# A change to a kernel

A Trainium2 kernel in raw Bass. Each change is traced through the code before it is run; then its result is given, and at the end why.

## The inputs

From the reference program:

~~~python
kernel_name = 'mk_recurrent_d1_jaxref_r8_dd72ae'
_drawn_inputs = setup_inputs
def setup_inputs(seed: int=0):
    np.random.seed(seed)
    _w = jnp.asarray
    def _L0_attn_setup():
        import jax, jax.numpy as jnp
        import numpy as np
        DIM = 512
        N_HEADS = 32
        HEAD_DIM = DIM // N_HEADS
        key = jax.random.key(seed)
        k0, k1, k2, k3, k4 = jax.random.split(key, 5)
        B, T = (2, 256)
        x = jax.random.normal(k0, (B, T, DIM), dtype=jnp.float32)
        s = 1.0 / np.sqrt(DIM)
        wq = jax.random.normal(k1, (DIM, DIM), dtype=jnp.float32) * s
        wk = jax.random.normal(k2, (DIM, HEAD_DIM), dtype=jnp.float32) * s
        wv = jax.random.normal(k3, (DIM, HEAD_DIM), dtype=jnp.float32) * s
        wo = jax.random.normal(k4, (DIM, DIM), dtype=jnp.float32) * s
        return {'x': x, 'wq': wq, 'wk': wk, 'wv': wv, 'wo': wo}
    _L0_attn_in = _L0_attn_setup()
    def _L0_ffn_setup():
        import jax, jax.numpy as jnp
        import numpy as np
        DIM = 512
        HID = 1376
        R = 16
        SCALING = 32.0 / 16.0
        def _lora_linear(x, w, a, b):
            base = jnp.einsum('bsd,od->bso', x, w)
            low = jnp.einsum('bsr,or->bso', jnp.einsum('bsd,rd->bsr', x, a), b)
            return base + low * SCALING
        key = jax.random.key(seed)
        ks = jax.random.split(key, 10)
        s_in = 1.0 / np.sqrt(DIM)
        s_hid = 1.0 / np.sqrt(HID)
        return {'x': jax.random.normal(ks[0], (4, 256, DIM), jnp.float32), 'w1': jax.random.normal(ks[1], (HID, DIM), jnp.float32) * s_in, 'w3': jax.random.normal(ks[2], (HID, DIM), jnp.float32) * s_in, 'w2': jax.random.normal(ks[3], (DIM, HID), jnp.float32) * s_hid, 'lora_A1': jax.random.normal(ks[4], (R, DIM), jnp.float32) * s_in, 'lora_B1': jax.random.normal(ks[5], (HID, R), jnp.float32) * 0.02, 'lora_A3': jax.random.normal(ks[6], (R, DIM), jnp.float32) * s_in, 'lora_B3': jax.random.normal(ks[7], (HID, R), jnp.float32) * 0.02, 'lora_A2': jax.random.normal(ks[8], (R, HID), jnp.float32) * s_hid, 'lora_B2': jax.random.normal(ks[9], (DIM, R), jnp.float32) * 0.02}
    _L0_ffn_in = _L0_ffn_setup()
    _d = {'L0_attn_x': _L0_attn_in['x'], 'L0_attn_wq': _L0_attn_in['wq'], 'L0_attn_wk': _L0_attn_in['wk'], 'L0_attn_wv': _L0_attn_in['wv'], 'L0_attn_wo': _L0_attn_in['wo'], 'L0_ffn_w1': _L0_ffn_in['w1'], 'L0_ffn_w3': _L0_ffn_in['w3'], 'L0_ffn_w2': _L0_ffn_in['w2'], 'L0_ffn_lora_A1': _L0_ffn_in['lora_A1'], 'L0_ffn_lora_B1': _L0_ffn_in['lora_B1'], 'L0_ffn_lora_A3': _L0_ffn_in['lora_A3'], 'L0_ffn_lora_B3': _L0_ffn_in['lora_B3'], 'L0_ffn_lora_A2': _L0_ffn_in['lora_A2'], 'L0_ffn_lora_B2': _L0_ffn_in['lora_B2']}
    _x0 = _d['L0_attn_x']
    _d['L0_attn_x'] = jax.random.normal(jax.random.fold_in(jax.random.key(seed), 1), (4, 256, 512), dtype=_x0.dtype)
    del _x0
    return _d
def setup_inputs(seed=0):
    import zlib
    import numpy as np
    out = dict(_drawn_inputs(seed))
    spreads = {}
    factors = {'L0_ffn_lora_A1': 4.384,
     'L0_ffn_lora_B1': 4.384,
     'L0_ffn_lora_A3': 3.008,
     'L0_ffn_lora_B3': 3.193,
     'L0_ffn_lora_A2': 3.146,
     'L0_ffn_lora_B2': 3.193}
    for name, (base, spread) in spreads.items():
        noise = np.random.default_rng([zlib.crc32(name.encode()), seed]).standard_normal(out[name].shape)
        drawn = base * np.exp(spread * noise) if base else spread * noise
        out[name] = jnp.asarray(drawn.astype(out[name].dtype))
    for name, factor in factors.items():
        out[name] = (out[name] * factor).astype(out[name].dtype)
    return out
~~~

## The kernel

This version passes the check below. Parts that the changes do not touch are left out, as marked.

~~~python
from contextlib import ExitStack
import numpy as np
import concourse.bass as bass
from concourse import mybir
F32 = mybir.dt.float32
F32R = mybir.dt.float32r
ALU = mybir.AluOpType
ACT = mybir.ActivationFunctionType
AX = mybir.AxisListType
P = 128
BATCH, SEQ, DIM = 4, 256, 512
TOK = BATCH * SEQ
HALF = TOK // 2
HID, RANK = 1376, 16
HEADS, HDIM = 32, 16
DT = DIM // P
HT = -(-HID // P)
HLAST = HID - (HT - 1) * P
LORA_SCALE = 2.0
LN_EPS = 1e-5
SCORE_SCALE = float(HDIM) ** -0.5
NEG = -1.0e30
UNITS = BATCH * HEADS // 8
RAW_RING = 4
AUX0, AUX_RING = 4, 4
KV_ROWS = 6 * HDIM + HDIM
Q_DMAS = 12
M_DMAS = 4
LROWS = 3 * RANK
KROWS = 100
LEAD = 14
def hid_rows(t):
    return P if t < HT - 1 else HLAST
def unit(u):
    return u // 8, (u % 8) // 2, u % 2
def plan():
    steps = [("ln", 0), ("ln", 1), ("w", "wkv", 0), ("xt", 0), ("xt", 1), ("w", "wq", 0), ("ln", 2),
             ("xt", 2), ("xt", 3), ("ln", 3), ("kv", 0), ("q", 0), ("xt", 4), ("xt", 5),
             ("ba", "w1", 0), ("xt", 6), ("xt", 7), ("ba", "w3", 0), ("kv", 1), ("vt", 0), ("vt", 1)]
    def hidden(n):
        t, i = n // 16, n % 16
        ahead = {3: "w1", 7: "w3"}.get(i) if t + 1 < HT else None
        return [("ffn1", t, i)] + ([("ba", ahead, t + 1)] if ahead else [])
    for n in range(LEAD):
        steps += hidden(n)
    per_slot = -(-(16 * HT - LEAD) // (UNITS + 2))
    at = LEAD
    for s in range(UNITS + 2):
        for k in range(per_slot):
            if at < 16 * HT:
                steps += hidden(at)
                at += 1
            a, b, c = s, s - 1, s - 2
            if 0 <= c < UNITS:
                steps += {0: [("pv", c)], 3: [("olt", c)], 5: [("ot", c)]}.get(k, [])
            if a < UNITS:
                steps += {0: [("max", a, 0)], 1: [("max", a, 1)], 3: [("max", a, 2)],
                          4: [("max", a, 3)], 5: [("max", a, 4)], 6: [("max", a, 5)],
                          8: [("mrow", a)]}.get(k, [])
            if 0 <= b < UNITS:
                steps += {2: [("exp", b, 0)], 3: [("exp", b, 1)], 4: [("exp", b, 2)],
                          5: [("exp", b, 3)], 6: [("exp", b, 4)], 7: [("exp", b, 5)]}.get(k, [])
            if s % 2 == 0 and s // 2 + 1 < UNITS // 2:
                if k == 2 and s // 2 + 1 < 4:
                    steps.append(("w", "wq", s // 2 + 1))
                if k == 8:
                    steps.append(("q", s // 2 + 1))
            if s >= UNITS - 2 and k == 6:
                steps.append(("ba", "w2", s - UNITS + 2))
    for half in range(2):
        for k in range(HT):
            if half == 0 and k + 4 < HT:
                steps.append(("ba", "w2", k + 4))
            if half == 0 and k == 0:
                steps += [("gsplit", 0, 0), ("gsplit", 0, 1)]
            n = half * HT + k + 2
            if n < 2 * HT:
                steps.append(("gsplit", n // HT, n % HT))
            if half == 0 and k >= HT - 4:
                steps += [("w", "wo", k - HT + 4), ("osplit", 0, k - HT + 4)]
            if half == 1 and 1 <= k < 5:
                steps.append(("osplit", 1, k - 1))
            if half == 1 and 5 <= k < 9:
                steps.append(("wo", 1, k - 5))
            if half == 0 and k == 0:
                steps += [("ffn2", 0, 0, 0), ("ffn2", 0, 0, 1)]
            elif half == 0 and k == 1:
                steps += [("ffn2", 0, 1, 0), ("ffn2", 0, 1, 1), ("ffn2", 0, 0, 2), ("ffn2", 0, 0, 3),
                          ("ffn2", 0, 1, 2), ("ffn2", 0, 1, 3)]
            elif half == 0 or k < HT - 4:
                steps += [("ffn2", half, k, d) for d in range(DT)]
            elif k == HT - 1:
                for d in range(DT):
                    steps += [("ffn2", 1, kk, d) for kk in range(HT - 4, HT)]
                    steps.append(("fin", 1, d))
        if half == 0:
            steps += [("wo", 0, d) for d in range(DT)]
            steps += [("fin", 0, d) for d in range(DT)]
    return steps
AUX_JOBS = {"xt", "kv", "vt", "ba", "q", "max", "mrow", "exp", "pv", "olt", "ot", "wo"}
def number(steps, kinds):
    return {s: n for n, s in enumerate(s for s in steps if s[0] in kinds)}
def mixed_block_kernel(nc, x, xT, wq, wkv, wo, w1, w1_last, w3, w3_last, w2T,
                       first_in, second_in, consts, outT):
    steps = plan()
# ... lines 106 to 108 left out
    merged_no = number(steps, {"ba"})
    raw_steps = [s for s in steps if s[0] in ("w", "ba", "fin")]
    raw_no = {s: n for n, s in enumerate(raw_steps)}
    lora_at = {("kv", 0): 0, ("xt", 4): 1, ("ffn1", 0, 0): 2}
    with ExitStack() as ctx:
        def sb(name, shape, dt=F32):
            return ctx.enter_context(nc.sbuf_tensor(name, shape, dt))
        def sem(name):
            return ctx.enter_context(nc.semaphore(name))
        bank = [ctx.enter_context(nc.psum_tensor(f"bank{i}", [P, 512], F32)) for i in range(8)]
        ident = sb("ident", [P, P])
        mask = sb("mask", [P, 2 * P])
        sel = sb("sel", [P, 2])
        lora_b = sb("lora_b", [P, HID], F32R)
        lora_a = sb("lora_a", [P, DIM], F32R)
        lora_a2 = sb("lora_a2", [LROWS, HID], F32R)
        lora_b2 = sb("lora_b2", [LROWS, DIM], F32R)
# ... lines 126 to 135 left out
        kst = sb("kst", [P, 2, TOK], F32R)
        vext = sb("vext", [P, 8, 32])
        rowmax = sb("rowmax", [P, 2, 4, 2])
        mrow = sb("mrow", [16, SEQ])
        msplit = sb("msplit", [P, 2, 4, 4], F32R)
        p0 = sb("p0", [P, 2, 2, 2, SEQ])
# ... lines 142 to 145 left out
        oT = sb("oT", [P, 4, TOK])
# ... lines 147 to 151 left out
        const_in = sem("const_in")
        lora_in = [sem(f"lora_in{r}") for r in range(3)]
        x_in = [sem(f"x_in{h}") for h in range(4)]
        raw_in = [sem(f"raw_in{i}") for i in range(RAW_RING)]
        q_moved = [sem(f"q_moved{i}") for i in range(2)]
        y_out = [sem(f"y_out{i}") for i in range(4)]
        aux_filled = sem("aux_filled")
        k_ones = sem("k_ones")
        v_ones = sem("v_ones")
        warm_ready = sem("warm_ready")
        lora_hi = sem("lora_hi")
        lora_lo = sem("lora_lo")
        lora_ready = sem("lora_ready")
# ... lines 165 to 178 left out
        h_ready = sem("h_ready")
        tanh_done = sem("tanh_done")
        gate_done = sem("gate_done")
# ... lines 182 to 200 left out
        def x_tile(i):
            return g[:, 7 + i // 2, (i % 2) * 512:(i % 2) * 512 + 512]
        def xn_tile(i):
            return g[:, 3 + i // 2, (i % 2) * 512:(i % 2) * 512 + 512]
        kv_rows = g[0:KV_ROWS, 2, :]
        g_flat = g[:].rearrange("p t n -> p (t n)")
        p0_flat = p0[:].rearrange("p a e b q -> p (a e b q)")
        lora_first = [(lora_a[0:LROWS, :], g_flat[0:LROWS, HID:HID + DIM], 0),
                      (lora_a[64:64 + LROWS, :], g_flat[64:64 + LROWS, HID:HID + DIM], 1),
                      (lora_a2[:], p0_flat[0:LROWS, 0:HID], 2)]
        lora_second = [(lora_b[0:LROWS, :], g_flat[0:LROWS, 0:HID], 0),
                       (lora_b[64:64 + LROWS, :], g_flat[64:64 + LROWS, 0:HID], 1),
                       (lora_b2[:], p0_flat[0:LROWS, HID:HID + DIM], 2)]
        def wait_read(eng, step):
            kind, *at = step
            last_reader = {
                "xt": lambda i: (xlo_ready, i + 1),
                "kv": lambda half: (k_ready, half + 1),
                "vt": lambda half: (v_ready, half + 1),
                "ba": lambda name, i: (merged, merged_no[step] + 1),
                "q": lambda k: (q_lo, k + 1),
                "max": lambda u, k: (max_done, 6 * u + k + 1),
                "mrow": lambda u: (mrow_ready, u + 1),
                "exp": lambda u, k: (exp_done, 6 * u + k + 1),
                "pv": lambda u: (ol_ready, u + 1),
                "olt": lambda u: (on_ready, u + 1),
                "ot": lambda u: (oT_ready, u + 1),
                "wo": lambda half, d: (s_read, DT * half + d + 1),
            }
            eng.wait_ge(*last_reader[kind](*at))
        def wait_filled(eng, step):
            eng.wait_ge(aux_filled, aux_no[step] + 1)
        def aux(step):
            return bank[AUX0 + aux_no[step] % AUX_RING]
        def split_dst(step, part):
            _, name, i = step
            if name == "wkv":
                return wkv_s[:, part]
            if name == "wq":
                return wq_s[:, i, part, :]
            if name == "wo":
                return stack[part][:, i, :]
            if name == "w2":
                if i < 4:
                    return wq_s[0:hid_rows(i), i, part, :]
                j = i - 4
                return xsplit[0:hid_rows(i), part, j // 2, (j % 2) * 512:(j % 2) * 512 + 512]
            m = hid_rows(i)
            tile = w13[:, i % 2, 0 if name == "w1" else 1, part, :]
            return tile.rearrange("p (c m) -> p c m", c=DT)[:, :, 0:m]
        def split_src(step):
            kind, name, i = step
            if kind == "ba":
                tile = weff[:, merged_no[step] % 2, :]
            else:
                tile = raw[:, raw_no[step] % RAW_RING, :]
            if name == "wkv":
                return tile[:, 0:DT * KV_ROWS].rearrange("p (c m) -> p c m", c=DT)
            if name in ("wq", "wo"):
                return tile
            return cut(tile, name, i)
        def cut(tile, name, i):
            if name == "w2":
                return tile[0:hid_rows(i)]
            return tile.rearrange("p (c m) -> p c m", c=DT)[:, :, 0:hid_rows(i)]
        def g_entry(half, k, part):
            n = (half * HT + k) % 4
            return w13[0:hid_rows(k), (n // 2 + 1) % 2, n % 2, part, :]
        def g_src(half, k):
            return g[0:hid_rows(k), k, half * HALF:(half + 1) * HALF]
        def o_hi_tile(o):
            return kst[:, o // 2, (o % 2) * 512:(o % 2) * 512 + 512]
        def o_lo_tile(o):
            return qsplit[:, o // 2, o % 2, :]
        block = ctx.enter_context(nc.Block())
        @block.sync
        def _(sp):
            def load_x(h):
                for i in (2 * h, 2 * h + 1):
                    sp.dma_start(x_tile(i), x[i * P:(i + 1) * P, :]).then_inc(x_in[h], 16)
# ... lines 281 to 285 left out
            def load_raw(step):
                n = raw_no[step]
                if n >= RAW_RING:
                    old = raw_steps[n - RAW_RING]
                    if old[0] == "w":
                        sp.wait_ge(w_lo, split_no[old] + 1)
                    elif old[0] == "ba":
                        sp.wait_ge(merged, merged_no[old] + 1)
                    else:
                        sp.wait_ge(y_ready, old[1] * DT + old[2] + 1)
                kind, name, i = step
                tile = raw[:, n % RAW_RING, :]
                if kind == "fin":
                    half, d = name, i
                    src = xT[d * P:(d + 1) * P, half * HALF:(half + 1) * HALF]
                    dst = tile
                elif name == "wkv":
                    src, dst = wkv, tile[:, 0:DT * KV_ROWS]
                elif name == "wq":
                    src, dst = wq[i], tile
                elif name == "wo":
                    src, dst = wo[i * P:(i + 1) * P, :], tile
                elif name == "w2":
                    src, dst = w2T[i * P:i * P + hid_rows(i), :], tile[0:hid_rows(i)]
                else:
                    main, last = (w1, w1_last) if name == "w1" else (w3, w3_last)
                    if i < HT - 1:
                        src, dst = main[i], tile
                    else:
                        src, dst = last, cut(tile, name, i)
                sp.dma_start(dst, src).then_inc(raw_in[n % RAW_RING], 16)
            def move_queries(k):
                sp.wait_ge(q_lo, k + 1)
                if k >= 2:
                    wait_filled(sp, ("exp", 2 * (k - 2) + 1, 5))
                for blk, part in enumerate((0, 1, 0)):
                    for j in range(4):
                        sp.dma_start(stack[k % 2][32 * blk:32 * blk + 32, j, :].bitcast(F32),
                                     qsplit[32 * j:32 * j + 32, k % 2, part, :].bitcast(F32)
                                     ).then_inc(q_moved[k % 2], 16)
            def move_maxima(u):
                b2 = u % 2
                sp.wait_ge(mrow_ready, u + 1)
                for j in range(4):
                    sp.dma_start(stack[(u // 2) % 2][96:100, j, b2 * SEQ:(b2 + 1) * SEQ].bitcast(F32),
                                 mrow[4 * j:4 * j + 4, :]).then_inc(m_moved, 16)
            def load_lora(r):
                for factors, came in ((lora_second, second_in), (lora_first, first_in)):
                    dst = factors[r][1]
                    for n in range(3):
                        rows = slice(n * RANK, (n + 1) * RANK)
                        sp.dma_start(dst[rows, :], came[r]).then_inc(lora_in[r], 16)
            load_raw(raw_steps[0])
            load_x(2)
            load_raw(raw_steps[1])
            load_lora(0)
            load_x(3)
            load_raw(raw_steps[2])
            load_lora(1)
            load_raw(raw_steps[3])
            load_lora(2)
            for step in steps:
                if step in raw_no and raw_no[step] + RAW_RING < len(raw_steps):
# ... lines 349 to 353 left out
                if step[0] == "fin":
                    _, half, d = step
                    sp.wait_ge(y_ready, half * DT + d + 1)
                    sp.dma_start(outT[d * P:(d + 1) * P, half * HALF:(half + 1) * HALF],
                                 y[:, d, :]).then_inc(y_out[d], 16)
            for d in range(DT):
                sp.wait_ge(y_out[d], 32)
        @block.tensor
        def _(pe):
            def take_bank(step):
                n = aux_no[step]
                if n >= AUX_RING:
                    wait_read(pe, aux_steps[n - AUX_RING])
                return aux(step)
            def three_passes(out, w_parts, m_parts, start, stop):
                pe.matmul(out, w_parts[0], m_parts[0], start=start, stop=False)
                pe.matmul(out, w_parts[0], m_parts[1], start=False, stop=False)
                return pe.matmul(out, w_parts[1], m_parts[0], start=False, stop=stop)
            def x_parts(c, half):
                return [xsplit[:, part, c, half * HALF:(half + 1) * HALF] for part in (0, 1)]
            def xt(step):
                i = step[1]
                ps = take_bank(step)
                pe.wait_ge(xn_ready, i + 1)
                for c in range(DT):
                    mm = pe.transpose(ps[:, c * P:(c + 1) * P], xn_tile(i)[:, c * P:(c + 1) * P], ident[:])
                mm.then_inc(aux_filled, 1)
            def kv(step):
                half = step[1]
                ps = take_bank(step)
                pe.wait_ge(w_lo, split_no[("w", "wkv", 0)] + 1)
                pe.wait_ge(xlo_ready, 4 * (half + 1))
                for c in range(DT):
                    mm = three_passes(ps[0:KV_ROWS, :], [wkv_s[:, part, c, :] for part in (0, 1)],
                                      x_parts(c, half), c == 0, c == DT - 1)
                mm.then_inc(aux_filled, 1)
            def vt(step):
                half = step[1]
                ps = take_bank(step)
                pe.wait_ge(kv_copied, half + 1)
                for i in range(4):
                    t0 = half * HALF + i * P
                    mm = pe.transpose(ps[:, i * KV_ROWS:(i + 1) * KV_ROWS], kv_rows[:, t0:t0 + P],
                                      ident[0:KV_ROWS, 0:KV_ROWS])
                mm.then_inc(aux_filled, 1)
            def ba(step):
                _, name, i = step
                ps = take_bank(step)
                m = hid_rows(i)
                r = {"w1": 0, "w3": 1, "w2": 2}[name]
                first, second = lora_first[r][0], lora_second[r][0]
                if i == 0:
                    pe.wait_ge(lora_ready, r + 1)
                if name == "w2":
                    mm = pe.matmul(ps[0:m, :], first[:, i * P:i * P + m], second, start=True, stop=True)
                else:
# ... lines 410 to 413 left out
            def q(step):
                half, o, _ = unit(2 * step[1])
                ps = take_bank(step)
                pe.wait_ge(w_lo, split_no[("w", "wq", o)] + 1)
                for c in range(DT):
                    mm = three_passes(ps[:, :], [wq_s[:, o, part, c * P:(c + 1) * P] for part in (0, 1)],
                                      x_parts(c, half), c == 0, c == DT - 1)
                mm.then_inc(aux_filled, 1)
            def ffn1(step):
                _, t, i = step
                half, w, c = i // 8, (i // 4) % 2, i % 4
# ... lines 425 to 457 left out
            def max_rows(step):
                u = step[1]
                ps = take_bank(step)
                pe.wait_ge(m_ready, u + 1)
                for qt in range(2):
                    mm = pe.transpose(ps[0:16, qt * P:(qt + 1) * P],
                                      msplit[:, qt].rearrange("p j r -> p (j r)").bitcast(F32), ident[:])
                mm.then_inc(aux_filled, 1)
            def shifted_scores(step):
# ... lines 467 to 470 left out
                ps = take_bank(step)
                if k == 0:
                    pe.wait_ge(m_moved, 16 * M_DMAS * (u + 1))
                    if u == 0:
                        pe.wait_ge(k_ones, 3)
                if k < 2:
                    mm = pe.matmul(ps[:, :], kst[0:KROWS, k, kcol + P:kcol + 2 * P],
                                   st[0:KROWS, :, b2 * SEQ + P:b2 * SEQ + 2 * P], start=True, stop=True)
# ... lines 479 to 483 left out
                mm.then_inc(aux_filled, 1)
            def pv(step):
                u = step[1]
                half, o, b2 = unit(u)
# ... lines 488 to 499 left out
            def olt(step):
                u = step[1]
                ps = take_bank(step)
                pe.wait_ge(ol_ready, u + 1)
                for n in range(4):
                    mm = pe.transpose(ps[:, n * P:(n + 1) * P], ol[:, n * P:(n + 1) * P], ident[:])
                mm.then_inc(aux_filled, 1)
            def ot(step):
                u = step[1]
                ps = take_bank(step)
                pe.wait_ge(on_ready, u + 1)
                for qt in range(2):
                    mm = pe.transpose(ps[:, qt * P:(qt + 1) * P], on[:, qt, :], ident[:])
                mm.then_inc(aux_filled, 1)
# ... lines 514 to 531 left out
            def out_proj(step):
                _, half, d = step
                ps = take_bank(step)
                if d == 0:
                    pe.wait_ge(o_lo, 4 * (half + 1))
                    pe.wait_ge(w_lo, split_no[("w", "wo", 3)] + 1)
                for o in range(4):
                    mm = three_passes(ps[:, :], [stack[part][:, o, d * P:(d + 1) * P] for part in (0, 1)],
                                      [o_hi_tile(o), o_lo_tile(o)], o == 0, o == 3)
                mm.then_inc(aux_filled, 1)
# ... lines 542 to 549 left out
        def _(act):
            def split_weight(step):
# ... lines 552 to 561 left out
                if name == "w2" and i == 0:
                    wait_filled(act, ("q", UNITS // 2 - 1))
                if name == "w2" and i == 4:
                    act.wait_ge(h_ready, 4 * HT)
                if name == "wo" and i == 0:
                    wait_filled(act, ("exp", UNITS - 1, 5))
                nc.scalar.copy(split_dst(step, 0), split_src(step)).then_inc(w_hi, 1)
            def split_lora(r):
                act.wait_ge(lora_in[r], 96)
                nc.scalar.copy(lora_second[r][0], lora_second[r][1]).then_inc(lora_hi, 1)
                nc.scalar.copy(lora_first[r][0], lora_first[r][1]).then_inc(lora_hi, 1)
                act.wait_ge(lora_lo, 2 * r + 2)
                nc.scalar.copy(lora_second[r][0][0:RANK], lora_second[r][1][0:RANK]).then_inc(lora_ready, 1)
            act.wait_ge(warm_ready, 1)
            nc.scalar.activation(warm[:, 1:2], warm[:, 0:1], ACT.Sqrt)
            for step in steps:
                kind = step[0]
                if step in lora_at:
                    split_lora(lora_at[step])
                if kind == "ln":
                    h = step[1]
                    act.wait_ge(var_ready, h + 1)
                    nc.scalar.activation(lnv[:, 1, 2 * h:2 * h + 2], lnv[:, 0, 2 * h:2 * h + 2],
# ... lines 585 to 670 left out
        def _(dve):
            links = [0]
            def link(ins):
                links[0] += 1
                ins.then_inc(chain, 1)
                dve.wait_ge(chain, links[0])
            def layernorm(h):
# ... lines 678 to 686 left out
                nc.vector.tensor_scalar(lnv[:, 0, cols], mv[:, cols, 1], LN_EPS, None,
                                        ALU.add).then_inc(var_ready, 1)
                dve.wait_ge(std_ready, h + 1)
                link(nc.vector.reciprocal(lnv[:, 2, cols], lnv[:, 1, cols]))
                link(nc.vector.scalar_tensor_tensor(out=lnv[:, 3, cols], in0=lnv[:, 2, cols], scalar=-0.5,
# ... lines 692 to 695 left out
                for i in two:
                    nc.vector.tensor_scalar(xn_tile(i), x_tile(i), mv[:, i, 0:1], lnv[:, 5, i:i + 1],
                                            ALU.subtract, ALU.mult).then_inc(xn_ready, 1)
            nc.vector.memset(warm[:], 1.0).then_inc(warm_ready, 1)
            for step in steps:
                kind = step[0]
                if kind == "ln":
                    layernorm(step[1])
                elif kind == "xt":
                    i = step[1]
                    wait_filled(dve, step)
                    dve.wait_ge(xhi_ready, i + 1)
                    nc.vector.tensor_tensor(xsplit[:, 1, :, i * P:(i + 1) * P],
                                            aux(step)[:].rearrange("p (c t) -> p c t", c=DT),
                                            xsplit[:, 0, :, i * P:(i + 1) * P].bitcast(F32),
                                            ALU.subtract).then_inc(xlo_ready, 1)
                elif kind == "kv":
                    half = step[1]
                    cols = slice(half * HALF, (half + 1) * HALF)
                    wait_filled(dve, step)
                    dve.wait_ge(kv_copied, half + 1)
                    if half == 0:
                        dve.wait_ge(const_in, 48)
                    for e in range(2):
                        last = nc.vector.tensor_scalar(kst[0:96, e, cols], aux(step)[0:96, :],
                                                       sel[0:96, e:e + 1], None, ALU.mult)
                    link(last)
# ... lines 723 to 727 left out
                elif kind == "vt":
                    half = step[1]
                    wait_filled(dve, step)
                    dve.wait_ge(v_ones, 2)
                    nc.vector.tensor_copy(
                        vext[:, 4 * half:4 * half + 4, 0:HDIM],
                        aux(step)[:, 0:4 * KV_ROWS].rearrange("p (i r) -> p i r", i=4)[:, :, 96:KV_ROWS]
                    ).then_inc(v_ready, 1)
                elif kind == "ba":
                    _, name, i = step
                    n = raw_no[step]
                    wait_filled(dve, step)
                    dve.wait_ge(raw_in[n % RAW_RING], 16 * (n // RAW_RING + 1))
                    m = merged_no[step]
                    if m >= 2:
                        before = list(merged_no)[m - 2]
                        dve.wait_ge(w_lo, split_no[before] + 1)
                    rows = hid_rows(i) if name == "w2" else P
                    ps = aux(step)[0:rows] if name == "w2" else aux(step)[:]
# ... lines 747 to 812 left out
                elif kind == "fin":
# ... lines 814 to 820 left out
                    ins.then_inc(f_read, 1)
                    dve.wait_ge(f_read, n + 1)
                    wait_filled(dve, ("wo", half, d))
                    if half == 1:
                        dve.wait_ge(y_out[d], 16)
                    ins = nc.vector.scalar_tensor_tensor(out=y[:, d, :], in0=gate, scalar=0.5,
                                                         in1=aux(("wo", half, d))[:], op0=ALU.mult, op1=ALU.mult)
                    ins.then_inc(s_read, 1)
                    dve.wait_ge(s_read, n + 1)
                    dve.wait_ge(raw_in[r % RAW_RING], 16 * (r // RAW_RING + 1))
                    nc.vector.tensor_tensor(y[:, d, :], y[:, d, :], raw[:, r % RAW_RING, :],
                                            ALU.add).then_inc(y_ready, 1)
        @block.gpsimd
        def _(pool):
            def lora_rows(r):
                first, first_raw, _ = lora_first[r]
                second, second_raw, _ = lora_second[r]
                pool.wait_ge(lora_hi, 2 * r + 2)
                nc.gpsimd.tensor_tensor(second[0:32], second_raw[0:32], second[0:32].bitcast(F32),
                                        ALU.subtract).then_inc(lora_lo, 1)
                pool.wait_ge(lora_lo, 2 * r + 1)
                nc.gpsimd.tensor_tensor(first[32:LROWS], first_raw[32:LROWS], first[32:LROWS].bitcast(F32),
                                        ALU.subtract).then_inc(lora_lo, 1)
                pool.wait_ge(lora_lo, 2 * r + 2)
            nc.gpsimd.memset(kst[96:P, :, :].bitcast(F32), 1.0).then_inc(k_ones, 1)
            pool.wait_ge(k_ones, 1)
            nc.gpsimd.memset(vext[:], 0.0).then_inc(v_ones, 1)
            pool.wait_ge(v_ones, 1)
            nc.gpsimd.memset(vext[:, :, HDIM:HDIM + 1], 1.0).then_inc(v_ones, 1)
            pool.wait_ge(v_ones, 2)
            pool.wait_ge(const_in, 48)
            for e in range(2):
                nc.gpsimd.tensor_scalar(kst[96:P, e, :], kst[96:P, e, :].bitcast(F32), sel[96:P, e:e + 1],
                                        None, ALU.mult).then_inc(k_ones, 1)
                pool.wait_ge(k_ones, e + 2)
            for step in steps:
                kind = step[0]
                if step in lora_at:
                    lora_rows(lora_at[step])
                if kind in ("w", "ba"):
                    pool.wait_ge(w_hi, split_no[step] + 1)
                    nc.gpsimd.tensor_tensor(split_dst(step, 1), split_src(step),
                                            split_dst(step, 0).bitcast(F32), ALU.subtract).then_inc(w_lo, 1)
                elif kind == "exp" and step[2] % 2 == 1:
                    _, u, k = step
                    pool.wait_ge(exp_done, 6 * u + k + 1)
                    if k == 1:
                        v = p1[:].rearrange("p e j q -> p (e j) q")
                    else:
                        v = p0[:, (k - 2) // 2].rearrange("p e j q -> p (e j) q")[:, :, 0:P]
                    nh = 8 if k == 1 else 4
                    nc.gpsimd.affine_select(out=v, in_=v, compare_op=ALU.is_ge, fill=0.0, base=0,
                                            pattern=[[0, nh], [1, P]], channel_multiplier=-1
                                            ).then_inc(p_masked, 1)
                elif kind == "osplit":
                    _, half, o = step
                    pool.wait_ge(o_hi, 4 * half + o + 1)
                    nc.gpsimd.tensor_tensor(o_lo_tile(o), oT[:, o, half * HALF:(half + 1) * HALF],
                                            o_hi_tile(o).bitcast(F32), ALU.subtract).then_inc(o_lo, 1)
def kernel(L0_attn_x, L0_attn_wq, L0_attn_wk, L0_attn_wv, L0_attn_wo, L0_ffn_w1, L0_ffn_w3, L0_ffn_w2,
# ... lines 881 to 884 left out
    main = (HT - 1) * P
    def tiles(w):
        wt = np.asarray(w).T
        n = wt.shape[1] // P
        whole = wt[:, :n * P].reshape(DT, P, n, P).transpose(2, 1, 0, 3).reshape(n, P, DT * P)
        last = wt[:, n * P:].reshape(DT, P, -1).transpose(1, 0, 2)
        return whole, last
    w1, w1_last = tiles(L0_ffn_w1)
    w3, w3_last = tiles(L0_ffn_w3)
    wq, _ = tiles(np.asarray(L0_attn_wq).T)
    wkv = np.concatenate([np.asarray(L0_attn_wk)] * 6 + [np.asarray(L0_attn_wv)], axis=1)
    wkv = wkv.reshape(DT, P, KV_ROWS).transpose(1, 0, 2).reshape(P, DT * KV_ROWS)
# ... lines 897 to 902 left out
    arrays = {
        "x": x, "xT": x.T, "wq": wq, "wkv": wkv, "wo": L0_attn_wo, "w1": w1, "w1_last": w1_last,
        "w3": w3, "w3_last": w3_last, "w2T": np.asarray(L0_ffn_w2).T,
        "A1": L0_ffn_lora_A1, "A3": L0_ffn_lora_A3, "B2T": np.asarray(L0_ffn_lora_B2).T,
        "B1T": np.asarray(L0_ffn_lora_B1).T, "B3T": np.asarray(L0_ffn_lora_B3).T, "A2": L0_ffn_lora_A2,
        "consts": consts,
    }
    arrays = {f"in_{k}": np.ascontiguousarray(v) for k, v in arrays.items()}
    nc = bacc.Bacc("TRN2", target_bir_lowering=False, num_devices=1)
    ap = {k[3:]: nc.dram_tensor(k, v.shape, F32, kind="ExternalInput").ap() for k, v in arrays.items()}
    outT = nc.dram_tensor("outT", (DIM, TOK), F32, kind="ExternalOutput").ap()
# ... lines 914 to 919 left out
~~~

## The check

Each version is built for the chip and then run in the instruction-level simulator with its race detector on. The run must end, and the outputs must be finite and agree with the reference within bounds. A version can fail by a data race, a semaphore race, a deadlock, NaN or inf, wrong values, a read of memory that it has not written, or a refusal by the build. The simulator fills memory that was never written with NaN and refuses most reads of bytes that still belong to an earlier tile. The race detector takes semaphore waits and drains, with what follows from them, as order. Queue order serves between TensorE's matmuls and transposes, except in the row-tile case below; on another engine it does not order a compute instruction's write after an earlier compute instruction's read, whatever the distance. It also counts as data races, when nothing orders them, two engines on one PSUM bank and 32-partition quadrant, reads included; two matmuls from different row tiles of one tiling mode into one bank and quadrant; and two Pool instructions in which different Q7 cores both read or both write the same 16 partitions, the cores being counted from each operand's start partition. A wait on an engine's compute instruction covers its earlier compute instructions. Most reads of SBUF or PSUM bytes last written under another tensor's name are refused, padding included.

## Change 1, to the kernel above

~~~diff
--- before.py
+++ after.py
@@ -28,35 +28,68 @@
 M_DMAS = 4
 LROWS = 3 * RANK
 KROWS = 100
-LEAD = 14
+PER_SLOT = 10
 def hid_rows(t):
     return P if t < HT - 1 else HLAST
 def unit(u):
     return u // 8, (u % 8) // 2, u % 2
 def plan():
-    steps = [("ln", 0), ("ln", 1), ("w", "wkv", 0), ("xt", 0), ("xt", 1), ("w", "wq", 0), ("ln", 2),
-             ("xt", 2), ("xt", 3), ("ln", 3), ("kv", 0), ("q", 0), ("xt", 4), ("xt", 5),
-             ("ba", "w1", 0), ("xt", 6), ("xt", 7), ("ba", "w3", 0), ("kv", 1), ("vt", 0), ("vt", 1)]
     def hidden(n):
         t, i = n // 16, n % 16
-        ahead = {3: "w1", 7: "w3"}.get(i) if t + 1 < HT else None
-        return [("ffn1", t, i)] + ([("ba", ahead, t + 1)] if ahead else [])
-    for n in range(LEAD):
+        group = [("ffn1", t, i)]
+        if t + 1 < HT:
+            group += {3: [("ba", "w1", t + 1)], 7: [("ba", "w3", t + 1)]}.get(i, [])
+        else:
+            group += {1: [("ba", "w2", 0)], 4: [("ba", "w2", 1)], 7: [("ba", "w2", 2)],
+                      10: [("ba", "w2", 3)], 12: [("gsplit", 0, 0)], 14: [("gsplit", 0, 1)]}.get(i, [])
+        return group
+    def down(half):
+        for k in range(HT):
+            ahead = []
+            if half == 0 and k + 4 < HT:
+                ahead.append(("ba", "w2", k + 4))
+            n = half * HT + k + 2
+            if n < 2 * HT:
+                ahead.append(("gsplit", n // HT, n % HT))
+            if half == 0 and k >= HT - 4:
+                ahead += [("w", "wo", k - HT + 4), ("osplit", 0, k - HT + 4)]
+            if half == 1 and 1 <= k < 5:
+                ahead.append(("osplit", 1, k - 1))
+            if half == 1 and 3 <= k < 7:
+                ahead.append(("wo", 1, k - 3))
+            if half == 0 and k < 2:
+                order = [(0, 0), (0, 1)] if k == 0 else [(1, 0), (1, 1), (0, 2), (0, 3), (1, 2), (1, 3)]
+            elif half == 0 or k < HT - 4:
+                order = [(k, d) for d in range(DT)]
+            else:
+                order = []
+            yield ahead
+            for kk, d in order:
+                yield [("ffn2", half, kk, d)]
+        if half == 1:
+            for d in range(DT):
+                yield [("ffn2", 1, k, d) for k in range(HT - 4, HT)] + [("fin", 1, d)]
+    steps = [("ln", 0), ("ln", 1), ("w", "wkv", 0), ("xt", 0), ("xt", 1), ("w", "wq", 0), ("xt", 2),
+             ("xt", 3), ("lora", 0, 0), ("lora", 1, 0), ("kv", 0), ("ba", "w1", 0), ("q", 0),
+             ("ba", "w3", 0), ("ln", 2)]
+    for n in range(8):
         steps += hidden(n)
-    per_slot = -(-(16 * HT - LEAD) // (UNITS + 2))
-    at = LEAD
+        steps += {0: [("xt", 4), ("xt", 5)], 1: [("ln", 3)], 4: [("xt", 6)], 5: [("xt", 7)],
+                  6: [("lora", 0, 1), ("lora", 1, 1)]}.get(n, [])
+    steps += [("kv", 1), ("vt", 0), ("vt", 1)]
+    main = [hidden(n) for n in range(8, 16 * HT)] + [x for x in down(0) if x]
+    at = 0
     for s in range(UNITS + 2):
-        for k in range(per_slot):
-            if at < 16 * HT:
-                steps += hidden(at)
-                at += 1
-            a, b, c = s, s - 1, s - 2
+        a, b, c = s, s - 1, s - 2
+        for k in range(PER_SLOT):
+            steps += main[at]
+            at += 1
+            if a < UNITS:
+                steps += {0: [("max", a, 0)], 1: [("max", a, 1)], 2: [("max", a, 2)],
+                          3: [("max", a, 3)], 4: [("max", a, 4)], 5: [("max", a, 5)],
+                          7: [("mrow", a)]}.get(k, [])
             if 0 <= c < UNITS:
-                steps += {0: [("pv", c)], 3: [("olt", c)], 5: [("ot", c)]}.get(k, [])
-            if a < UNITS:
-                steps += {0: [("max", a, 0)], 1: [("max", a, 1)], 3: [("max", a, 2)],
-                          4: [("max", a, 3)], 5: [("max", a, 4)], 6: [("max", a, 5)],
-                          8: [("mrow", a)]}.get(k, [])
+                steps += {1: [("pv", c)], 4: [("olt", c)], 8: [("ot", c)]}.get(k, [])
             if 0 <= b < UNITS:
                 steps += {2: [("exp", b, 0)], 3: [("exp", b, 1)], 4: [("exp", b, 2)],
                           5: [("exp", b, 3)], 6: [("exp", b, 4)], 7: [("exp", b, 5)]}.get(k, [])
@@ -65,37 +98,13 @@
                     steps.append(("w", "wq", s // 2 + 1))
                 if k == 8:
                     steps.append(("q", s // 2 + 1))
-            if s >= UNITS - 2 and k == 6:
-                steps.append(("ba", "w2", s - UNITS + 2))
-    for half in range(2):
-        for k in range(HT):
-            if half == 0 and k + 4 < HT:
-                steps.append(("ba", "w2", k + 4))
-            if half == 0 and k == 0:
-                steps += [("gsplit", 0, 0), ("gsplit", 0, 1)]
-            n = half * HT + k + 2
-            if n < 2 * HT:
-                steps.append(("gsplit", n // HT, n % HT))
-            if half == 0 and k >= HT - 4:
-                steps += [("w", "wo", k - HT + 4), ("osplit", 0, k - HT + 4)]
-            if half == 1 and 1 <= k < 5:
-                steps.append(("osplit", 1, k - 1))
-            if half == 1 and 5 <= k < 9:
-                steps.append(("wo", 1, k - 5))
-            if half == 0 and k == 0:
-                steps += [("ffn2", 0, 0, 0), ("ffn2", 0, 0, 1)]
-            elif half == 0 and k == 1:
-                steps += [("ffn2", 0, 1, 0), ("ffn2", 0, 1, 1), ("ffn2", 0, 0, 2), ("ffn2", 0, 0, 3),
-                          ("ffn2", 0, 1, 2), ("ffn2", 0, 1, 3)]
-            elif half == 0 or k < HT - 4:
-                steps += [("ffn2", half, k, d) for d in range(DT)]
-            elif k == HT - 1:
-                for d in range(DT):
-                    steps += [("ffn2", 1, kk, d) for kk in range(HT - 4, HT)]
-                    steps.append(("fin", 1, d))
-        if half == 0:
-            steps += [("wo", 0, d) for d in range(DT)]
-            steps += [("fin", 0, d) for d in range(DT)]
+            if s == 0 and k == 5:
+                steps.append(("lora", 2, 0))
+    for group in main[at:]:
+        steps += group
+    steps += [("wo", 0, d) for d in range(DT)] + [("fin", 0, d) for d in range(DT)]
+    for group in down(1):
+        steps += group
     return steps
 AUX_JOBS = {"xt", "kv", "vt", "ba", "q", "max", "mrow", "exp", "pv", "olt", "ot", "wo"}
 def number(steps, kinds):
@@ -109,7 +118,7 @@
     merged_no = number(steps, {"ba"})
     raw_steps = [s for s in steps if s[0] in ("w", "ba", "fin")]
     raw_no = {s: n for n, s in enumerate(raw_steps)}
-    lora_at = {("kv", 0): 0, ("xt", 4): 1, ("ffn1", 0, 0): 2}
+    lora_steps = [s for s in steps if s[0] == "lora"]
     with ExitStack() as ctx:
         def sb(name, shape, dt=F32):
             return ctx.enter_context(nc.sbuf_tensor(name, shape, dt))
@@ -156,8 +165,6 @@
         q_moved = [sem(f"q_moved{i}") for i in range(2)]
         y_out = [sem(f"y_out{i}") for i in range(4)]
         aux_filled = sem("aux_filled")
-        k_ones = sem("k_ones")
-        v_ones = sem("v_ones")
         warm_ready = sem("warm_ready")
         lora_hi = sem("lora_hi")
         lora_lo = sem("lora_lo")
@@ -205,12 +212,16 @@
         kv_rows = g[0:KV_ROWS, 2, :]
         g_flat = g[:].rearrange("p t n -> p (t n)")
         p0_flat = p0[:].rearrange("p a e b q -> p (a e b q)")
-        lora_first = [(lora_a[0:LROWS, :], g_flat[0:LROWS, HID:HID + DIM], 0),
-                      (lora_a[64:64 + LROWS, :], g_flat[64:64 + LROWS, HID:HID + DIM], 1),
-                      (lora_a2[:], p0_flat[0:LROWS, 0:HID], 2)]
-        lora_second = [(lora_b[0:LROWS, :], g_flat[0:LROWS, 0:HID], 0),
-                       (lora_b[64:64 + LROWS, :], g_flat[64:64 + LROWS, 0:HID], 1),
-                       (lora_b2[:], p0_flat[0:LROWS, HID:HID + DIM], 2)]
+        def lora_cols(r, part):
+            if r == 2:
+                return slice(0, DIM)
+            return slice(0, 2 * P) if part == 0 else slice(2 * P, HID)
+        lora_first = [(lora_a[0:LROWS, :], g_flat[0:LROWS, HID:HID + DIM]),
+                      (lora_a[64:64 + LROWS, :], g_flat[64:64 + LROWS, HID:HID + DIM]),
+                      (lora_a2[:], p0_flat[0:LROWS, 0:HID])]
+        lora_second = [(lora_b[0:LROWS, :], g_flat[0:LROWS, 0:HID]),
+                       (lora_b[64:64 + LROWS, :], g_flat[64:64 + LROWS, 0:HID]),
+                       (lora_b2[:], p0_flat[0:LROWS, HID:HID + DIM])]
         def wait_read(eng, step):
             kind, *at = step
             last_reader = {
@@ -330,19 +341,16 @@
                     sp.dma_start(stack[(u // 2) % 2][96:100, j, b2 * SEQ:(b2 + 1) * SEQ].bitcast(F32),
                                  mrow[4 * j:4 * j + 4, :]).then_inc(m_moved, 16)
             def load_lora(r):
-                for factors, came in ((lora_second, second_in), (lora_first, first_in)):
-                    dst = factors[r][1]
-                    for n in range(3):
-                        rows = slice(n * RANK, (n + 1) * RANK)
-                        sp.dma_start(dst[rows, :], came[r]).then_inc(lora_in[r], 16)
+                sp.dma_start(lora_first[r][1], first_in[r]).then_inc(lora_in[r], 16)
+                sp.dma_start(lora_second[r][1], second_in[r]).then_inc(lora_in[r], 16)
             load_raw(raw_steps[0])
-            load_x(2)
             load_raw(raw_steps[1])
             load_lora(0)
+            load_lora(1)
+            load_raw(raw_steps[2])
+            load_raw(raw_steps[3])
+            load_x(2)
             load_x(3)
-            load_raw(raw_steps[2])
-            load_lora(1)
-            load_raw(raw_steps[3])
             load_lora(2)
             for step in steps:
                 if step in raw_no and raw_no[step] + RAW_RING < len(raw_steps):
@@ -402,8 +410,10 @@
                 m = hid_rows(i)
                 r = {"w1": 0, "w3": 1, "w2": 2}[name]
                 first, second = lora_first[r][0], lora_second[r][0]
-                if i == 0:
-                    pe.wait_ge(lora_ready, r + 1)
+                if name == "w2":
+                    pe.wait_ge(lora_ready, len(lora_steps))
+                else:
+                    pe.wait_ge(lora_ready, lora_steps.index(("lora", r, 0 if i < 2 else 1)) + 1)
                 if name == "w2":
                     mm = pe.matmul(ps[0:m, :], first[:, i * P:i * P + m], second, start=True, stop=True)
                 else:
@@ -471,8 +481,6 @@
                 ps = take_bank(step)
                 if k == 0:
                     pe.wait_ge(m_moved, 16 * M_DMAS * (u + 1))
-                    if u == 0:
-                        pe.wait_ge(k_ones, 3)
                 if k < 2:
                     mm = pe.matmul(ps[:, :], kst[0:KROWS, k, kcol + P:kcol + 2 * P],
                                    st[0:KROWS, :, b2 * SEQ + P:b2 * SEQ + 2 * P], start=True, stop=True)
@@ -566,19 +574,20 @@
                 if name == "wo" and i == 0:
                     wait_filled(act, ("exp", UNITS - 1, 5))
                 nc.scalar.copy(split_dst(step, 0), split_src(step)).then_inc(w_hi, 1)
-            def split_lora(r):
-                act.wait_ge(lora_in[r], 96)
-                nc.scalar.copy(lora_second[r][0], lora_second[r][1]).then_inc(lora_hi, 1)
-                nc.scalar.copy(lora_first[r][0], lora_first[r][1]).then_inc(lora_hi, 1)
-                act.wait_ge(lora_lo, 2 * r + 2)
-                nc.scalar.copy(lora_second[r][0][0:RANK], lora_second[r][1][0:RANK]).then_inc(lora_ready, 1)
+            def split_lora(step):
+                _, r, part = step
+                cols = lora_cols(r, part)
+                act.wait_ge(lora_in[r], 32)
+                nc.scalar.copy(lora_second[r][0][:, cols], lora_second[r][1][:, cols]).then_inc(lora_hi, 1)
+                if part == 0:
+                    nc.scalar.copy(lora_first[r][0], lora_first[r][1]).then_inc(lora_hi, 1)
             act.wait_ge(warm_ready, 1)
             nc.scalar.activation(warm[:, 1:2], warm[:, 0:1], ACT.Sqrt)
             for step in steps:
                 kind = step[0]
-                if step in lora_at:
-                    split_lora(lora_at[step])
-                if kind == "ln":
+                if kind == "lora":
+                    split_lora(step)
+                elif kind == "ln":
                     h = step[1]
                     act.wait_ge(var_ready, h + 1)
                     nc.scalar.activation(lnv[:, 1, 2 * h:2 * h + 2], lnv[:, 0, 2 * h:2 * h + 2],
@@ -697,6 +706,9 @@
                     nc.vector.tensor_scalar(xn_tile(i), x_tile(i), mv[:, i, 0:1], lnv[:, 5, i:i + 1],
                                             ALU.subtract, ALU.mult).then_inc(xn_ready, 1)
             nc.vector.memset(warm[:], 1.0).then_inc(warm_ready, 1)
+            link(nc.vector.memset(vext[:], 0.0))
+            link(nc.vector.memset(vext[:, :, HDIM:HDIM + 1], 1.0))
+            link(nc.vector.memset(kst[96:P, :, :].bitcast(F32), 1.0))
             for step in steps:
                 kind = step[0]
                 if kind == "ln":
@@ -716,6 +728,8 @@
                     dve.wait_ge(kv_copied, half + 1)
                     if half == 0:
                         dve.wait_ge(const_in, 48)
+                    nc.vector.tensor_scalar(kst[96:P, half, :], kst[96:P, half, :].bitcast(F32),
+                                            sel[96:P, half:half + 1], None, ALU.mult)
                     for e in range(2):
                         last = nc.vector.tensor_scalar(kst[0:96, e, cols], aux(step)[0:96, :],
                                                        sel[0:96, e:e + 1], None, ALU.mult)
@@ -728,7 +742,6 @@
                 elif kind == "vt":
                     half = step[1]
                     wait_filled(dve, step)
-                    dve.wait_ge(v_ones, 2)
                     nc.vector.tensor_copy(
                         vext[:, 4 * half:4 * half + 4, 0:HDIM],
                         aux(step)[:, 0:4 * KV_ROWS].rearrange("p (i r) -> p i r", i=4)[:, :, 96:KV_ROWS]
@@ -832,32 +845,27 @@
                                             ALU.add).then_inc(y_ready, 1)
         @block.gpsimd
         def _(pool):
-            def lora_rows(r):
-                first, first_raw, _ = lora_first[r]
-                second, second_raw, _ = lora_second[r]
-                pool.wait_ge(lora_hi, 2 * r + 2)
-                nc.gpsimd.tensor_tensor(second[0:32], second_raw[0:32], second[0:32].bitcast(F32),
-                                        ALU.subtract).then_inc(lora_lo, 1)
-                pool.wait_ge(lora_lo, 2 * r + 1)
-                nc.gpsimd.tensor_tensor(first[32:LROWS], first_raw[32:LROWS], first[32:LROWS].bitcast(F32),
-                                        ALU.subtract).then_inc(lora_lo, 1)
-                pool.wait_ge(lora_lo, 2 * r + 2)
-            nc.gpsimd.memset(kst[96:P, :, :].bitcast(F32), 1.0).then_inc(k_ones, 1)
-            pool.wait_ge(k_ones, 1)
-            nc.gpsimd.memset(vext[:], 0.0).then_inc(v_ones, 1)
-            pool.wait_ge(v_ones, 1)
-            nc.gpsimd.memset(vext[:, :, HDIM:HDIM + 1], 1.0).then_inc(v_ones, 1)
-            pool.wait_ge(v_ones, 2)
-            pool.wait_ge(const_in, 48)
-            for e in range(2):
-                nc.gpsimd.tensor_scalar(kst[96:P, e, :], kst[96:P, e, :].bitcast(F32), sel[96:P, e:e + 1],
-                                        None, ALU.mult).then_inc(k_ones, 1)
-                pool.wait_ge(k_ones, e + 2)
+            def lora_rows(step):
+                _, r, part = step
+                cols = lora_cols(r, part)
+                done = lora_steps.index(step)
+                his = sum(2 - s[2] for s in lora_steps[:done + 1])
+                (first, first_raw), (second, second_raw) = lora_first[r], lora_second[r]
+                pool.wait_ge(lora_hi, his)
+                nc.gpsimd.tensor_tensor(second[0:32, cols], second_raw[0:32, cols],
+                                        second[0:32, cols].bitcast(F32), ALU.subtract).then_inc(lora_lo, 1)
+                pool.wait_ge(lora_lo, his - 1 + part)
+                if part == 0:
+                    nc.gpsimd.tensor_tensor(first[32:LROWS], first_raw[32:LROWS],
+                                            first[32:LROWS].bitcast(F32), ALU.subtract).then_inc(lora_lo, 1)
+                    pool.wait_ge(lora_lo, his)
+                nc.gpsimd.tensor_copy(second[0:RANK, cols], second_raw[0:RANK, cols]).then_inc(lora_ready, 1)
+                pool.wait_ge(lora_ready, done + 1)
             for step in steps:
                 kind = step[0]
-                if step in lora_at:
-                    lora_rows(lora_at[step])
-                if kind in ("w", "ba"):
+                if kind == "lora":
+                    lora_rows(step)
+                elif kind in ("w", "ba"):
                     pool.wait_ge(w_hi, split_no[step] + 1)
                     nc.gpsimd.tensor_tensor(split_dst(step, 1), split_src(step),
                                             split_dst(step, 0).bitcast(F32), ALU.subtract).then_inc(w_lo, 1)
@@ -907,6 +915,8 @@
         "B1T": np.asarray(L0_ffn_lora_B1).T, "B3T": np.asarray(L0_ffn_lora_B3).T, "A2": L0_ffn_lora_A2,
         "consts": consts,
     }
+    for k in ("A1", "A3", "A2", "B1T", "B3T", "B2T"):
+        arrays[k] = np.concatenate([np.asarray(arrays[k])] * 3, axis=0)
     arrays = {f"in_{k}": np.ascontiguousarray(v) for k, v in arrays.items()}
     nc = bacc.Bacc("TRN2", target_bir_lowering=False, num_devices=1)
     ap = {k[3:]: nc.dram_tensor(k, v.shape, F32, kind="ExternalInput").ap() for k, v in arrays.items()}
~~~

### Trace

1. Hunks in order.
   - `plan()` is rewritten: `PER_SLOT = 10`, and new `("lora", r, part)` steps. The `w2` merges and first two `gsplit`s move into tile 10 of `ffn1`, and the start of `down(0)` runs inside the slots.
   - `lora_at` becomes `lora_steps`; `k_ones` and `v_ones` go.
   - `lora_cols` cuts `lora_second` at column 256 for r=0,1.
   - `load_lora` issues two DMAs per r, not six.
   - The PE waits in `ba` index `lora_steps`; the `k_ones` wait goes.
   - `split_lora` on ACT loses its `lora_lo` wait and its final copy.
   - DVE takes the memsets of `vext` and `kst[96:P]` and the `sel` scaling.
   - Pool's `lora_rows` gains the final copy and `lora_ready`.
   - The host stacks the factors three times.

2. DMA count. `act.wait_ge(lora_in[r], 32)` matches two DMAs of 16. Only the full sum satisfies it, so both have landed. The stacked host arrays have 48 rows, equal to `LROWS`. How `first_in` and `second_in` are formed is in left-out lines of `kernel`.

3. Lora semaphores. `lora_steps` in plan order is (0,0), (1,0), (0,1), (1,1), (2,0).
   - `his` is 2, 4, 5, 6, 8, which equals the ACT increments (two for part 0, one for part 1).
   - Pool's `lora_lo` wait for (0,0) is 1, then 2. For (0,1) it is 5-1+1 = 5. For (2,0) it is 7, then 8. All match the increments.
   - The copy onto `second[0:RANK]` comes after the wait for the subtraction that wrote `second[0:32]`, so the Pool write after write is closed.

4. PE's `lora_ready`. `ba` with i<2 waits 1 (w1) or 2 (w3); columns 0:256 are tiles 0 and 1, so part 0 suffices. For i≥2 it waits 3 or 4. `w2` waits 5. The (0,1) and (1,1) steps follow `hidden(6)`, while `("ba","w1",2)` follows `ffn1(1,3)`, so no cycle appears here.

5. Ones and zeros. DVE writes `vext`, then the one column, then `kst[96:P]`, each through `link`. At kv(0) it scales `kst[96:P, 0, :]`, at kv(1) `kst[96:P, 1, :]`, and `link(last)` covers both. `sel` is guarded by `const_in`. Score matmuls come after both kv steps, and `k_ready` follows the link in lines partly unseen. Memset and tensor_scalar start at partition 96 on both sides. DVE's own chain replaces the removed `v_ones` wait, and `k_ready` replaces PE's removed `k_ones` wait.

6. `w2` in the last tile. `hidden(161)` is main index 153, slot 15, while q(7) is at slot 12, k=8. ACT's `wait_filled(act, ("q", 7))` precedes the write to `wq_s`. `("ba","w2",4)` opens `down(0)` at main index 168, after `ffn1(10,15)` in plan order; the `h_ready` wait of 44 looks satisfiable. `gsplit` 0 and 1 go to `w13` slot 1, used by tile 9; tile 10 holds slot 0. The body of `gsplit` is left out, so its waits are not judged.

7. Who releases the raw lora bytes in `g`? `lora_second[0][1]` is `g_flat[0:48, 0:1376]`, and `[1]` the same at partitions 64:112. Each `g` tile has 1024 columns, so these bytes are tile 0 and columns 0:352 of tile 1. Part 1 reads columns 256:1376. `g[:, 0, 0:512]` is the hidden product of tile 0, half 0, whose sums are complete at `ffn1(0,7)`. The overlap is columns 256:512, then 512:1024 with half 1.

8. Was that closed before the change? Yes: all lora work for r=0,1 ended in one `lora_ready`, on which `("ba", w, 0)` waited before its weights could be split for `ffn1(0, …)`. Any write of `g` tile 0 therefore followed every raw read.

9. Is it closed now? Weights for tile 0 need only (0,0) and (1,0). Part 1 sits after `hidden(6)`:
   - ACT copies columns 256:1376 to the hi parts and continues, since its `lora_lo` wait is gone.
   - Pool waits for `lora_hi` 5, subtracts from `second_raw[0:32, cols]`, then copies `second_raw[0:RANK, cols]`; then the same for r=1 with 6.

   The printed Pool loop has no hidden-product work, so the product in `g` is written by another engine, on a path from `ffn1(0,7)`.

10. Which waits could carry Pool's part 1 reads to that writer?
    - `w_lo` for (w1,1) is incremented at the step after `ffn1(0,3)`, before part 1 in Pool's queue.
    - `w_lo` for (w3,1) comes after `ffn1(0,7)`, and its matmuls are `ffn1(1,4)` on.
    - DVE's `ba` waits are for splits two merges back: (w1,1) waits for (w1,0), (w3,1) for (w3,0).
    - `lora_ready` 3 and 4 are awaited by PE only at tile 2's merges.
    - `xt` 6 and 7 involve no Pool work.

    So nothing printed orders the Pool reads of `g[0:32, 0, 256:512]` and `g[64:96, 0, 256:512]` before the write of tile 0. Lines of `ffn1` and its DVE and ACT handling are left out; none of those lines is altered by the diff. The tile 1 columns are ordered through `ffn1(1,4)` and the `w_lo` of (w3,1).

11. Does `p0` close likewise? For r=2 the raw bytes are `p0_flat[0:48, 0:1888]`, read by Pool at slot 0, k=5. Scores of unit 0 go to `p0` at slot 1, from `exp` (0,2) on. Formerly ACT waited `lora_lo` itself and then copied, so ACT knew that Pool's earlier subtractions were done. Now ACT waits for nothing of Pool's after (2,0). `("w","wq",1)` is at slot 0, k=2, so its `w_lo` is earlier than (2,0). `p_masked` reaches consumers only later. `lora_ready` 5 is awaited only by `w2` merges in slot 15. This is a second unordered pair: Pool reading the raw factors against the exponentials' write.

12. Is timing likely to hide it? The detector takes only waits and drains, with what follows from them, as order between engines, so a late write on the clock does not help. The Trainium skill's GPSIMD page describes Pool as slow on two-input elementwise work, so long Pool reads may truly be overtaken, but the unordered pair is enough.

13. Weighing. The counts, new DVE setup and PE waits close. Two reuses of scratch bytes lost the wait that ordered Pool's reads before the next writer: `g` tile 0, met first, and `p0`. Only unseen waits could save them. The forecast is a data race, first on `g` tile 0 between Pool's lora part 1 reads and the hidden product's write.

Verdict before the run: it fails with a data race (chance of passing: 18 in 100).

### Result

The version failed with a data race.

~~~text
RaceCondition: Single-core race (core 0)
WRITE(g) without proper synchronization with prior op READ(g) which is Activation instruction #26, but this WRITE is only synchronized with Activation instructions through #25.
Prior Instruction I-2629 : ACT TensorCopy wait:S[lora_in0]>=32 out=[dt.float32r@lora_b_set+256:[[1376, 48], [1, 1120]]] in=[dt.float32@g_set+256:[[11264, 48], [1, 1120]]]  update:S[lora_hi]++1
Current Instruction I-3368 : DVE TensorScalarPtr wait:S[h_ready]>=2 out=[dt.float32@g_set:[[11264, 128], [1, 512]]] in=[dt.float32@u_t_set:[[1024, 128], [1, 512]], 0.5, dt.float32@bank1_set:[[512, 128], [1, 512]]] op0=AluOpType.mult reverse0=False op1=AluOpType.mult reverse1=False apply_transpose=False is_tensor_scalar_addr=False is_scalar_tensor_tensor=True is_tensor_tensor_scan=False negate_second_output=False  update:S[gate_done]++1
~~~

## Trying a fix

Steps 7 to 10 found this reuse. DVE I-3368, waiting for `h_ready` 2, overwrites columns 256:512 of `g`; the reader named is ACT I-2629, instruction #26, rather than Pool. DVE needs `lora_ready` 3 and 4, which cover both readers. Step 11's `p0` needs `lora_ready` 5 before unit 0's exponentials.

~~~diff
--- before.py
+++ after.py
@@ -482,4 +482,6 @@
                 if k == 0:
                     pe.wait_ge(m_moved, 16 * M_DMAS * (u + 1))
+                    if u == 0:
+                        pe.wait_ge(lora_ready, len(lora_steps))
                 if k < 2:
                     mm = pe.matmul(ps[:, :], kst[0:KROWS, k, kcol + P:kcol + 2 * P],
@@ -714,4 +716,6 @@
                 if kind == "ln":
                     layernorm(step[1])
+                elif kind == "lora" and step[2] == 1:
+                    dve.wait_ge(lora_ready, lora_steps.index(step) + 1)
                 elif kind == "xt":
                     i = step[1]
~~~

Pool raises `lora_ready` after `lora_hi`, so each new wait covers the ACT and Pool reads. DVE meets both part 1 steps before `ffn1(0,7)`; PE's wait likely reaches the exponentials through `aux_filled`. PE's wait names work earlier in `plan()`, and DVE's names Pool's work in its own step, where neither ACT nor Pool waits for DVE, so no cycle is expected. The main risk is a fault hidden so far, above all the early `gsplit` steps, whose waits are left out. Chance of passing: 66 in 100.

The patched version passed the check.

The run confirms that the two added waits suffice for the check; the patched version was not run on a chip. It cures the `g` fault by real order, giving up the overlap of the part 1 split with tile 0's first product. The `p0` wait was not tested alone: its path through `aux_filled` rests on left-out ACT lines, and it holds PE from `("exp", 0, 0)`, though `p0` is first written at `("exp", 0, 2)`.

## Why change 1 failed

The rule is the checker's: only waits and drains, with what follows from them, order two engines. Before the change, PE's wait for `lora_ready` `r + 1` at `i == 0` kept tile 0 behind every raw read of `g`. After it, tile 0's merges wait for part 0 alone, and no wait orders ACT's part 1 copy before DVE's product. The Trainium skill's architecture overview calls unsynchronised concurrent access a real hazard; a product landing before the read would corrupt the factors on a chip (not run).

The trace in hindsight. The forecast of a data race was right; steps 7 to 10 decided it.

Step 13 is false in "between Pool's lora part 1 reads and the hidden product's write": the reported reader is ACT. Step 9 had the ACT copy in view, but step 10 tested only Pool. Two phrases are too narrow, without effect on the verdict. Step 11's "only by `w2` merges in slot 15" holds for merges 0 to 2; merge 3 and the later ones, from slot 16 on, wait for 5 too. Step 10's "only at tile 2's merges" should read from tile 2 on. Step 1 is too wide in "The `w2` merges": only merges 0 to 3 move into tile 10.

The first result settles that the unseen `ffn1` lines supply no order for the ACT read. Step 11's `p0` race rests partly on left-out ACT lines and was never reported; the patched version orders it together with the `g` reads, so no run shows whether it alone would have failed.

To carry over. When a staged load is split and its second part is postponed, list every later writer of the scratch bytes it still reads, and check each reading engine, the copying one as well as the subtracting one, for a wait or a drain that orders its read before that write.
